# A change to a kernel

A Trainium2 kernel in raw Bass. Each change is traced through the code before it is run; then its result is given, and at the end why.

## The inputs

From the reference program:

~~~python
kernel_name = 'mk_adaln_d1_jaxref_r8_6d157e'
~~~

The reference program's inputs, by name, type and shape:

~~~text
L0_attn_x: float32 [2, 1024, 128]
L0_attn_Wk: float32 [128, 128]
L0_attn_Wq: float32 [128, 128]
L0_attn_Wv: float32 [128, 128]
L0_attn_Wo: float32 [128, 128]
L0_attn_bo: float32 [128]
L0_attn_kln_w: float32 [8]
L0_attn_kln_b: float32 [8]
L0_attn_qln_w: float32 [8]
L0_attn_qln_b: float32 [8]
L0_ffn_router_w: float32 [128, 8]
L0_ffn_w1: float32 [8, 128, 512]
L0_ffn_b1: float32 [8, 512]
L0_ffn_w2: float32 [8, 512, 128]
L0_ffn_b2: float32 [8, 128]
L0_c: float32 [2, 128]
L0_wmod: float32 [128, 768]
~~~

## The kernel

This version passes the check below. Parts that the changes do not touch are left out, as marked.

~~~python
from contextlib import ExitStack
import concourse.bass as bass
from concourse import mybir
F32 = mybir.dt.float32
BF16 = mybir.dt.bfloat16
I32 = mybir.dt.int32
U32 = mybir.dt.uint32
ALU = mybir.AluOpType
ACT = mybir.ActivationFunctionType
AX = mybir.AxisListType
P = 128
EPS = 1e-5
NEG = -1e30
FAR = 1e6
Q_PART = [0, 0, 1, 0, 2, 1]
K_PART = [0, 1, 0, 2, 0, 1]
TERMS = len(Q_PART)
SAFE = 64.0
BF16_ONES = 1.0 + 0x3F80 / 2.0 ** 23
def adaln_block(nc, x, Wk, Wq, Wv, Wo, bo, kln_w, kln_b, qln_w, qln_b,
                router_w, w1, b1, w2, b2, c, wmod, out):
    B, T, D = x.shape
    HD = kln_w.shape[0]
    H = D // HD
    E = router_w.shape[1]
    F = w1.shape[2]
    FC = F // P
    NT = T // P
    TT = B * NT
    CAP = B * T // E
    NS = E * CAP
    SPE = CAP // P
    NP = H // 2
    SCALE = 1.0 / float(HD) ** 0.5
    XW = D + 4
    assert D == P and HD == 8 and E == 8 and NT == 8 and T * 4 == 8 * 512
    KM = TERMS * HD
    ON_POOL = 2 * (Q_PART.count(2) + K_PART.count(2) + K_PART.count(1))
    STACK_DMAS = [4 * TERMS - ON_POOL, 4 * TERMS]
    ALL_QUERIES = [[(0, 0, 4)], [(0, 4, 4)], [(1, 1, 3), (3, 3, 1)], [(1, 4, 4)],
                   [(2, 2, 2), (6, 6, 2)], [(2, 4, 4)], [(3, 4, 4)], [(4, 4, 4)], [(5, 5, 3), (7, 7, 1)]]
    FIRST_HALF = [[(0, 0, 4)], [(1, 1, 3), (3, 3, 1)], [(2, 2, 2)]]
    SECOND_HALF = [[(0, 4, 4)], [(1, 4, 4)], [(2, 4, 4)], [(3, 4, 4)], [(4, 4, 4)], [(5, 5, 3), (7, 7, 1)],
                   [(6, 6, 2)]]
    ROUNDS = ([(0, p, ALL_QUERIES, 0, NT) for p in range(NP)]
              + [(1, p, FIRST_HALF, 0, NT // 2) for p in range(NP)]
              + [(1, p, SECOND_HALF, NT // 2, NT // 2) for p in range(NP)])
    NR = len(ROUNDS)
    NU = [len(r[2]) for r in ROUNDS]
    FIRST = [sum(NU[:r]) for r in range(NR + 1)]
    WHERE = [(r, u) for r in range(NR) for u in range(NU[r])]
    TOTAL = len(WHERE)
    TOKEN_UNIT = {9: 4, 3: 1, 7: 5}
    def masked(n):
        r, u = WHERE[n]
        return any(j == i0 for j, i0, _ in ROUNDS[r][2][u])
    def width(n):
        r, u = WHERE[n]
        return sum(count for _, _, count in ROUNDS[r][2][u]) * P
    STAGES = TT // 4
    STEPS = ["turn", "project", "modulate", "turn_h", "logits", "counts"]
    ORDER = [(0, "turn"), (1, "turn"), (0, "project"), (0, "modulate"), (0, "turn_h"), (0, "logits"),
             (0, "counts"), (1, "project"), (1, "modulate"), (1, "turn_h"), (1, "logits"), (1, "counts"),
             (2, "turn"), (2, "project"), (2, "modulate"), (2, "turn_h"), (2, "logits"), (2, "counts")]
    ORDER += [(3, step) for step in STEPS]
    ON_PE = [step for step in ORDER if step[1] != "modulate"]
    SIDE = {(0, 2): ("parts", 0), (0, 6): ("parts", 1), (1, 2): ("parts", 2), (1, 6): ("parts", 3),
            (2, 2): ("rows", 0), (3, 2): ("bias", 0), (3, 6): ("bias", 1)}
    for item, at in zip(ORDER, ((9, 0), (16, 0), (16, 1), (16, 2), (17, 2), (17, 4), (18, 0), (18, 3), (19, 0),
                                (19, 4), (19, 6), (20, 2), (20, 5), (21, 0), (21, 1), (22, 1), (22, 3), (22, 5))):
        SIDE[at] = item
    assert B == 2 and NT == 8 and STAGES == 4 and len(set(SIDE)) == len(SIDE)
    ROUTER_EXP = {(18, 1): 0, (20, 3): 1, (23, 0): 2}
    SCATTERS = {18: 3, 19: 1, 20: 3, 21: 1, 22: 2, 23: 2}
    UNITS = [(half, e) for half in range(SPE) for e in range(E)]
    GROUP = E // 2
    NY = 4
    assert SPE == 2
    xs_dram = nc.dram_tensor("dispatched", [NS, XW], F32, kind="Internal").ap()
    xl_dram = nc.dram_tensor("dispatched_last", [NS, XW], F32, kind="Internal").ap()
    out_rows = out.rearrange("b t d -> (b t) d")
    with ExitStack() as ctx:
        def sb(name, shape, dt=F32):
            return ctx.enter_context(nc.sbuf_tensor(name, shape, dt))
        def ps(name, shape):
            return ctx.enter_context(nc.psum_tensor(name, shape, F32))
        def sem(name):
            return ctx.enter_context(nc.semaphore(name))
# ... lines 89 to 99 left out
        zeros = sb("zeros", [P, XW * SPE])
        epsc = sb("epsc", [P, 1])
        warm = sb("warm", [P, 1])
        xt = sb("xt", [P, TT, D])
        wst = sb("wst", [P, 2, D])
        wmean = sb("wmean", [P, 2 * H])
# ... lines 106 to 131 left out
        bst = sb("bst", [P, NT, 6])
        mv = sb("mv", [P, NT, 2])
        nw = sb("nw", [P, 4, NT])
        xn = sb("xn", [P, NT, D])
        hT = sb("hT", [P, T])
        sq = sb("sq", [P, 2, 512])
        var = sb("var", [P, 4, 64])
        std = sb("std", [P, 256])
        rstd = sb("rstd", [P, 256])
        qkn = sb("qkn", [P, NT, 2, D])
        qkf = sb("qkf", [P, 2, 512])
# ... lines 143 to 152 left out
        NPB = 4
# ... lines 154 to 171 left out
            "p (s e w) -> p s e w", s=SPE, e=E)
        back = sb("back", [P, SPE, E], U32)
        none = sb("none", [P, SPE, E])
        few = sb("few", [1, 2, E])
        late = sb("late", [1, 1], I32)
        xeT = sb("xeT", [P, 2, P])
        hid = qkn[:, :, :, :].rearrange("p t a d -> p (t a d)")[:, 0:2 * FC * P].rearrange("p (b f c) -> p b f c", b=2, f=FC)
        ye = sb("ye", [P, NY, D])
        yw = gsign[:, :, :, :].rearrange("p b i d -> p (b i) d")
        b2b = xn
        l_small = sem("l_small")
        l_wm = sem("l_wm")
        l_x = [sem(f"l_x{b}") for b in range(B)]
        l_qkv = sem("l_qkv")
        l_late = sem("l_late")
        l_ffn = sem("l_ffn")
        l_b2 = sem("l_b2")
        k_pool = sem("k_pool")
        c_T = sem("c_T")
        c_cp = sem("c_cp")
        c_exp = sem("c_exp")
        c_silu = sem("c_silu")
        c_mod = sem("c_mod")
        c_modc = sem("c_modc")
        w_qk = sem("w_qk")
# ... lines 197 to 200 left out
        n_std = sem("n_std")
        n_f = sem("n_f")
        n_a = sem("n_a")
        n_xn = sem("n_xn")
        n_T = sem("n_T")
        n_h = sem("n_h")
# ... lines 207 to 209 left out
        q_sq = sem("q_sq")
        q_var = sem("q_var")
        q_std = sem("q_std")
        q_n = sem("q_n")
        q_T = sem("q_T")
        q_f = sem("q_f")
# ... lines 216 to 218 left out
        k_st = [sem(f"k_st{b}") for b in range(B)]
        c_ep = sem("c_ep")
        k_qz = sem("k_qz")
        c_mc = sem("c_mc")
# ... lines 223 to 271 left out
        K_POOL = 4
        block = ctx.enter_context(nc.Block())
        def read_flag(engine, word, name):
            register = engine.alloc_register(name)
            engine.reg_load(register, word[0:1, 0:1])
            return engine.snap(register)
        def stack_part(engine, b, part, placed, sides=(0, 1)):
            for a in sides:
                order = (Q_PART, K_PART)[a]
                for g in range(2):
                    for n in range(TERMS):
                        if order[n] == part:
                            at = 64 * g + HD * n
                            engine.dma_start(stack[b][at:at + HD, a, :, :],
                                             parts[64 * g:64 * g + 64, a, part, :]).then_inc(placed, 16)
        @block.sync
        def _(sp):
            sp.dma_start(crow[:, :], c).then_inc(l_small, 16)
            sp.dma_start(xt[:, 0:NT, :], x[0].rearrange("(t p) d -> p t d", p=P)).then_inc(l_x[0], 16)
            for n, v in enumerate((qln_w, qln_b, kln_w, kln_b)):
                sp.dma_start(lnr[n:n + 1, :], v.rearrange("(a s) -> a s", a=1)).then_inc(l_small, 16)
            sp.dma_start(b1r[:, :], b1).then_inc(l_small, 16)
            sp.dma_start(wm[:, :], wmod).then_inc(l_wm, 16)
            for n, w in enumerate((Wq, Wk)):
                sp.dma_start(wst[:, n, :], w).then_inc(l_qkv, 16)
            sp.dma_start(wv[:, :], Wv).then_inc(l_qkv, 16)
            for n, v in enumerate((qln_w, qln_b, kln_w, kln_b)):
                sp.dma_start(lnb[:, n, :], v.rearrange("(a s) -> a s", a=1)).then_inc(l_late, 16)
            for b in range(1, B):
                sp.dma_start(xt[:, b * NT:(b + 1) * NT, :],
                             x[b].rearrange("(t p) d -> p t d", p=P)).then_inc(l_x[b], 16)
            sp.dma_start(wo[:, :], Wo).then_inc(l_late, 16)
            sp.dma_start(bob[:, :], bo.partition_broadcast(P)).then_inc(l_late, 16)
            sp.dma_start(rw[:, :], router_w).then_inc(l_late, 16)
            def stack_shift(b):
                sp.wait_ge(m_p, 3 * (b + 1))
                for g in range(2):
                    for n in range(3):
                        at = 64 * g + KM + n
                        sp.dma_start(stack[b][at:at + 1, 0, :, :],
                                     mparts[NP * g:NP * g + NP, n, :]).then_inc(m_d[b], 16)
            sp.wait_ge(k_st[0], 1)
            sp.wait_ge(q_r, 3)
# ... lines 315 to 340 left out
            def write_result(r):
                sp.wait_ge(t_v, ORDER.index((r, "project")) + 1)
                b, t0 = divmod(4 * r, NT)
                sp.dma_start(out[b].rearrange("(t p) d -> p t d", p=P)[:, t0:t0 + 4, :],
                             xt[:, 4 * r:4 * r + 4, :]).then_inc(f_o, 16)
            def read_rows(rows, into, half, done):
                for g in range(2):
                    experts = slice(GROUP * g, GROUP * (g + 1))
                    sp.dma_start(into[:, half, experts, :], rows.rearrange(
                        "(e s p) w -> p s e w", s=SPE, p=P)[:, half, experts, :]).then_inc(done[2 * half + g], 16)
# ... lines 351 to 369 left out
        def _(pool):
            chain = [0]
            def link(ins):
                chain[0] += 1
                ins.then_inc(g_ch, 1)
                pool.wait_ge(g_ch, chain[0])
            def fill_stack(b):
                for a, value in enumerate((0.0, BF16_ONES)):
                    ins = nc.gpsimd.memset(stack[b][:, a, :, :].rearrange("p h t -> p (h t)").bitcast(F32), value)
                ins.then_inc(k_st[b], 1)
# ... lines 380 to 403 left out
            def third_parts():
                for n in range(4):
                    half, a = divmod(n, 2)
                    pool.wait_ge(q_2, n + 1)
                    nc.gpsimd.tensor_tensor(parts[:, a, 2, 512 * half:512 * half + 512], res[:, n % 2, :],
                                            parts[:, a, 1, 512 * half:512 * half + 512],
                                            ALU.subtract).then_inc(q_3, 1)
            def scatter(t):
                stage = t // 4
                if t % 4 == 0:
                    pool.wait_ge(t_v, ORDER.index((stage, "counts")) + 1)
                nc.gpsimd.indirect_dma_start(
                    out=(xl_dram if stage == STAGES - 1 else xs_dram)[:, :],
                    out_offset=bass.IndirectOffsetOnAxis(ap=slot[:, t:t + 1], axis=0),
                    in_=h2[:, t % NT, :], in_offset=None, bounds_check=NS - 1,
                    oob_is_err=False).then_inc(d_d[stage], 16)
            def mask_units():
                sent = 0
                for n in range(TOTAL):
                    r, u = WHERE[n]
                    if masked(n):
                        pool.wait_ge(s_exp, n + 1)
                        at = 0
                        for j, i0, count in ROUNDS[r][2][u]:
                            if j == i0:
                                v = pbuf[n % NPB][:, :, at:at + P]
                                ins = nc.gpsimd.affine_select(
                                    out=v, in_=v, compare_op=ALU.is_ge, fill=0.0, base=0,
                                    pattern=[[0, 2], [1, P]], channel_multiplier=-1)
                            at += count * P
                        ins.then_inc(s_mask, 1)
                    if u == NU[r] - 1 and r in SCATTERS:
# ... lines 436 to 454 left out
                        ap=back[:, half, e:e + 1], axis=0),
                    in_=ye[:, n % NY, :], in_offset=None, bounds_check=B * T - 1,
                    oob_is_err=False, compute_op=ALU.add).then_inc(y_d[n % NY], 16)
        @block.scalar
        def _(act):
            act.wait_ge(c_cp, 1)
            nc.scalar.activation(silu[:, 0, :], cT[:, :], ACT.Exp, scale=-1.0).then_inc(c_exp, 1)
            def token_std(count, tiles):
                act.wait_ge(n_mv, count)
                nc.scalar.activation(nw[:, 0, tiles], mv[:, tiles, 1], ACT.Sqrt, bias=epsc[:, :]).then_inc(n_std, 1)
            act.wait_ge(c_ep, 1)
            nc.scalar.activation(warm[:, :], epsc[:, :], ACT.Sqrt).then_inc(a_ch, 1)
            token_std(1, slice(0, NT))
            act.wait_ge(c_modc, 1)
            def router_exp(stage):
                act.wait_ge(t_l, stage + 1)
                tiles = slice(4 * (stage % 2), 4 * (stage % 2) + 4)
                nc.scalar.activation(rt[:, 1, tiles, :], rt[:, 0, tiles, :], ACT.Exp).then_inc(t_e, 1)
            def modulate(b, half, src):
                act.wait_ge(n_T, 2 * b + half + 1)
                if b:
                    act.wait_ge(q_mm, 4)
                    act.wait_ge(v_mm, 2)
                nc.scalar.activation(hT[:, 512 * half:512 * half + 512], src[:, :], ACT.Identity,
                                     bias=modc[:, 0, b:b + 1], scale=modc[:, 1, b:b + 1]).then_inc(n_h, 1)
            def squares(b):
                for n in range(4):
                    act.wait_ge(q_mm, 4 * b + n + 1)
                    if 4 * b + n >= 2:
                        act.wait_ge(q_var, 4 * b + n - 1)
                    nc.scalar.activation(sq[:, n % 2, :], psS[n // 2][:, n % 2, :],
                                         ACT.Square).then_inc(q_sq, 1)
                act.wait_ge(q_var, 4 * b + 4)
                act.wait_ge(c_ep, 1)
                if b:
                    act.wait_ge(q_n, 4)
                nc.scalar.activation(std[:, :], var[:, :, :].rearrange("p a c -> p (a c)"), ACT.Sqrt,
                                     bias=epsc[:, :], scale=1.0 / HD).then_inc(q_std, 1)
            def copy_v(b, src):
                for n in range(2):
                    act.wait_ge(v_mm, 2 * b + n + 1)
                    t0 = b * NT + 4 * n
                    nc.scalar.activation(v9[:, t0:t0 + 4, :, 0:HD],
                                         src[n][:, :].rearrange("p (t h s) -> p t h s", t=4, h=H),
                                         ACT.Copy).then_inc(v_cp, 1)
            def second(n):
                half, a = divmod(n, 2)
                act.wait_ge(q_r, n + 1)
                nc.scalar.activation(parts[:, a, 1, 512 * half:512 * half + 512], res[:, n % 2, :],
                                     ACT.Copy).then_inc(q_2, 1)
            for half in range(2):
                modulate(0, half, (psN, psM)[half])
            token_std(2, slice(0, NT))
            squares(0)
            copy_v(0, psO)
            act.wait_ge(n_f, 1)
            act.wait_ge(n_T, 2)
            for t in range(NT):
                ins = nc.scalar.activation(xn[:, t, :], xt[:, NT + t, :], ACT.Identity, bias=nw[:, 1, t:t + 1],
                                           scale=nw[:, 3, t:t + 1])
                if t % 4 == 3:
                    ins.then_inc(n_a, 1)
            for n in range(4):
                act.wait_ge(q_T, n + 1)
                if n >= 2:
                    act.wait_ge(q_r, n - 1)
                a = n % 2
                nc.scalar.activation(qkf[:, n % 2, :], (psN, psM)[n % 2][:, :], ACT.Identity,
                                     bias=lncol[:, 2 * a + 1:2 * a + 2],
                                     scale=lncol[:, 2 * a:2 * a + 1]).then_inc(q_f, 1)
                if n >= 1:
                    second(n - 1)
                if n == 3:
                    modulate(1, 0, psO[0])
            second(3)
            modulate(1, 1, psO[1])
            act.wait_ge(c_bs, 1)
            nc.scalar.activation(bsum[:, 4:6], bsum[:, 2:4], ACT.Sqrt).then_inc(c_bq, 1)
            squares(1)
            copy_v(1, (psN, psM))
            act.wait_ge(c_mr, 1)
            for b in range(B):
                ins = nc.scalar.activation(modr[:, b, :, :].rearrange("p a d -> p (a d)"), psO[b][:, :], ACT.Copy)
            ins.then_inc(c_mc, 1)
            for n in range(TOTAL):
                w = width(n)
                act.wait_ge(s_mm, n + 1)
                if n >= NPB:
                    act.wait_ge(s_pv, n - NPB + 1)
                nc.scalar.activation(pbuf[n % NPB][:, :, 0:w], psS[n % 2][:, :, 0:w], ACT.Exp).then_inc(s_exp, 1)
                if WHERE[n] in ROUTER_EXP:
                    router_exp(ROUTER_EXP[WHERE[n]])
            act.wait_ge(a_ch, 1)
            nc.scalar.activation(warm[:, :], epsc[:, :], ACT.Sqrt).then_inc(a_ch, 1)
            token_std(3, slice(4, NT))
            act.wait_ge(a_ch, 2)
            nc.scalar.activation(warm[:, :], epsc[:, :], ACT.Exp).then_inc(a_ch, 1)
            router_exp(STAGES - 1)
            for n, (half, e) in enumerate(UNITS):
                act.wait_ge(x_i, n // GROUP + 1)
                if n >= NY:
                    act.wait_ge(y_cp, n - NY + 1)
                nc.scalar.activation(yw[:, n % NY, :], modr[:, 0, 3, :], ACT.Copy,
                                     scale=xe[:, half, e, D + 1:D + 2]).then_inc(w_a, 1)
                act.wait_ge(h_mm, 2 * n + 1)
                if n >= 2:
                    act.wait_ge(y_mm, n - 1)
                for f in range(2):
                    ins = nc.scalar.activation(hid[:, n % 2, f, :], psS[n % 2][:, 0, P * f:P * f + P], ACT.Relu,
                                               bias=b1c[:, f, e:e + 1])
                ins.then_inc(h_a, 1)
        @block.vector
        def _(dve):
            chain = [0]
            V = nc.vector
            def link(ins):
                chain[0] += 1
                ins.then_inc(v_ch, 1)
                dve.wait_ge(v_ch, chain[0])
            def rsqrt(v, scale, a, y, t, r):
                link(V.tensor_scalar(a, v, scale, EPS, ALU.mult, ALU.add))
                link(V.tensor_scalar(t.bitcast(I32), a.bitcast(I32), 1, None, ALU.arith_shift_right))
                link(V.tensor_scalar(y.bitcast(I32), t.bitcast(I32), -1.0, float(0x5f3759df), ALU.mult, ALU.add))
                for i in range(3):
                    link(V.tensor_tensor(t, y, y, ALU.mult))
                    link(V.scalar_tensor_tensor(out=t, in0=a, scalar=-0.5, in1=t, op0=ALU.mult, op1=ALU.mult))
                    link(V.scalar_tensor_tensor(out=(r if i == 2 else y), in0=t, scalar=1.5, in1=y,
                                                op0=ALU.add, op1=ALU.mult))
            def tile_stats(src, tiles):
                for t in tiles:
                    ins = V.bn_stats(bst[:, t, :], src(t))
                link(ins)
            def tile_moments(tiles):
                for t in tiles:
                    ins = V.bn_aggr(mv[:, t, :], bst[:, t, :])
                return ins
            def tile_rstd(tiles, count):
                tile_moments(tiles).then_inc(n_mv, 1)
                dve.wait_ge(n_std, count)
                link(V.reciprocal(nw[:, 3, tiles.start:tiles.stop], nw[:, 0, tiles.start:tiles.stop]))
            def tile_rsqrt(t0, t1):
                link(tile_moments(range(t0, t1)))
                rsqrt(mv[:, t0:t1, 1], 1.0, *(nw[:, i, t0:t1] for i in range(4)))
            def normalised(b, half):
                for t in range(4 * half, 4 * half + 4):
                    ins = V.tensor_scalar(xn[:, t, :], xt[:, b * NT + t, :], mv[:, t, 0:1], nw[:, 3, t:t + 1],
                                          ALU.subtract, ALU.mult)
                ins.then_inc(n_xn, 1)
            V.memset(epsc[:, :], EPS).then_inc(c_ep, 1)
            for b in range(2):
                V.memset(psO[b][:, :], 0.0)
            dve.wait_ge(c_T, 1)
            V.tensor_copy(cT[:, :], psM[:, 0:B]).then_inc(c_cp, 1)
            V.tensor_copy(lnT[:, :], psM[0:HD, 4:8])
            V.tensor_copy(b1c[:, :, :].rearrange("p c e -> p (c e)"), psM[:, 32:32 + FC * E]).then_inc(c_cp, 1)
            dve.wait_ge(l_x[0], 16)
            tile_stats(lambda t: xt[:, t, :], range(NT))
            dve.wait_ge(c_exp, 1)
            link(V.tensor_scalar(silu[:, 1, :], silu[:, 0, :], 1.0, None, ALU.add))
            link(V.reciprocal(silu[:, 2, :], silu[:, 1, :]))
            V.tensor_tensor(sT[:, :], cT[:, :], silu[:, 2, :], ALU.mult).then_inc(c_silu, 1)
            tile_rstd(range(NT), 1)
            normalised(0, 0)
            normalised(0, 1)
            dve.wait_ge(c_mod, 1)
            V.tensor_copy(modc[:, 0, :], psM[:, 64:64 + B])
            V.tensor_scalar(modc[:, 1, :], psM[:, 64 + B:64 + 2 * B], 1.0, None, ALU.add)
            V.tensor_scalar(lncol[:, 0:2], psM[:, 72:74], SCALE, None, ALU.mult)
            V.tensor_copy(lncol[:, 2:4], psM[:, 74:76]).then_inc(c_modc, 1)
            dve.wait_ge(l_qkv, 48)
            link(V.tensor_reduce(wmean[:, :], wst[:, :, :].rearrange("p a (h s) -> p (a h) s", s=HD), AX.X, ALU.add))
            link(V.scalar_tensor_tensor(
                out=wcen[:, :, :].rearrange("p a (h s) -> p (a h) s", s=HD),
                in0=wmean[:, :].rearrange("p (h o) -> p h o", o=1).to_broadcast([P, 2 * H, HD]),
                scalar=-1.0 / HD, in1=wst[:, :, :].rearrange("p a (h s) -> p (a h) s", s=HD),
                op0=ALU.mult, op1=ALU.add))
            for a in range(2):
                ins = V.tensor_copy(wqk[:, a, :].rearrange("k (g s p) -> k g s p", g=2, s=HD),
                                    wcen[:, a, :].rearrange("k (p g s) -> k g s p", g=2, s=HD))
            ins.then_inc(w_qk, 1)
            dve.wait_ge(l_x[1], 16)
            dve.wait_ge(n_xn, 2)
            tile_stats(lambda t: xt[:, NT + t, :], range(NT))
            tile_moments(range(NT)).then_inc(n_mv, 1)
            dve.wait_ge(n_std, 2)
            link(V.reciprocal(nw[:, 3, :], nw[:, 0, :]))
            V.scalar_tensor_tensor(out=nw[:, 1, :], in0=mv[:, :, 0], scalar=-1.0, in1=nw[:, 3, :],
                                   op0=ALU.mult, op1=ALU.mult).then_inc(n_f, 1)
            def sums(b):
                for n in range(4):
                    dve.wait_ge(q_sq, 4 * b + n + 1)
                    V.tensor_reduce(var[:, n, :].rearrange("p (c h) -> p c h", h=NP),
                                    sq[:, n % 2, :].rearrange("p (c s h) -> p c h s", s=HD, h=NP),
                                    AX.X, ALU.add).then_inc(q_var, 1)
                dve.wait_ge(q_std, b + 1)
                link(V.reciprocal(rstd[:, :], std[:, :]))
            def scaled(n, src):
                V.tensor_tensor(
                    qkn[:, 2 * n:2 * n + 2, :, :].rearrange("p t a (g s h) -> p (t a g) s h", g=2, s=HD),
                    src.rearrange("p (c s h) -> p c s h", s=HD, h=NP),
                    rstd[:, 64 * n:64 * n + 64].rearrange("p (c o h) -> p c o h", o=1, h=NP).to_broadcast(
                        [P, 8, HD, NP]), ALU.mult).then_inc(q_n, 1)
            sums(0)
            for n in range(4):
                scaled(n, psS[n // 2][:, n % 2, :])
            for n in range(4):
                half, a = divmod(n, 2)
                dve.wait_ge(q_f, n + 1)
                first = parts[:, a, 0, 512 * half:512 * half + 512]
                link(V.tensor_copy(first, qkf[:, n % 2, :]))
                if n >= 2:
                    dve.wait_ge(q_3, n - 1)
                V.tensor_tensor(res[:, n % 2, :], qkf[:, n % 2, :], first, ALU.subtract).then_inc(q_r, 1)
            dve.wait_ge(l_late, 16 * 7)
            w_, b_ = lnb[:, 0:4:2, :], lnb[:, 1:4:2, :]
# ... lines 670 to 698 left out
            def split(n):
# ... lines 700 to 710 left out
                link(V.tensor_copy(first, qkf[:, n % 2, :]))
                link(V.tensor_tensor(res[:, n % 2, :], qkf[:, n % 2, :], first, ALU.subtract))
                link(V.tensor_copy(second, res[:, n % 2, :]))
                V.tensor_tensor(third, res[:, n % 2, :], second, ALU.subtract).then_inc(b_3, 1)
            def mod_rows():
                dve.wait_ge(c_mc, 1)
# ... lines 717 to 739 left out
            def add_bias(b):
                dve.wait_ge(c_modc, 2)
                xs = xt[:, b * NT:(b + 1) * NT, :]
                link(V.tensor_tensor(xs, xs, bog[:, b:b + 1, :].to_broadcast([P, NT, D]), ALU.add))
            def lay_q(r):
                b, p, _, t0, count = ROUNDS[r]
                if r == 0:
                    dve.wait_ge(k_qz, 1)
                if p == 0 and t0 == 0:
                    dve.wait_ge(st_d[b], 16 * STACK_DMAS[b])
                    dve.wait_ge(st_g, 16 * ON_POOL)
                if r >= 2:
                    dve.wait_ge(s_mm, FIRST[r - 1])
                cols = slice(t0 * P, (t0 + count) * P)
                V.tensor_copy(qz[0:64, r % 2, 0, cols], stack[b][0:64, 0, p, cols])
                V.tensor_copy(qz[64:128, r % 2, 1, cols], stack[b][64:128, 0, p, cols]).then_inc(q_z, 1)
            m_chain = [0]
            def m_link(ins):
                m_chain[0] += 1
                ins.then_inc(m_ch, 1)
                dve.wait_ge(m_ch, m_chain[0])
            def maxima(b):
# ... lines 762 to 765 left out
                for i in range(NT):
                    for h in range(H):
# ... lines 768 to 773 left out
                        V.tensor_tensor_reduce(out=mtmp[:, 0:w],
                                               in0=psS[m % 2][:, :, :].rearrange("p a c -> p (a c)")[:, 0:w],
                                               in1=mask[:, T - w:T], scale=1.0, scalar=-3e38,
                                               op0=ALU.add, op1=ALU.max,
                                               accum_out=mx[:, i, g * NP + p:g * NP + p + 1]).then_inc(m_rd, 1)
# ... lines 779 to 795 left out
                dve.wait_ge(m_p, 3 * b + 2)
                V.tensor_tensor(mparts[:, 2, :], mres[:, :], mparts[:, 1, :], ALU.subtract).then_inc(m_p, 1)
                dve.wait_ge(m_d[b], 16 * 6)
            def copy_sums(r):
                t0, count = ROUNDS[r][3:]
                cols = slice(t0 // 2 * P, (t0 + count) // 2 * P)
                dve.wait_ge(s_pv, FIRST[r + 1])
                if r >= 2:
                    dve.wait_ge(o_mm, r - 1)
                V.tensor_copy(ots[:, r % 2, cols], psO[r % 2][:, cols]).then_inc(o_cp, 1)
            def divide(r):
                b, p, _, t0, count = ROUNDS[r]
# ... lines 808 to 819 left out
            def router(stage, step):
# ... lines 821 to 838 left out
                if step == "modulate":
# ... lines 840 to 849 left out
                    link(V.memset(h2[:, tiles, D:XW], 0.0))
                    V.tensor_scalar(h2[:, tiles, D], tokid[:, t0:t0 + 4], 1.0, None, ALU.add).then_inc(t_v, 1)
                if step == "logits":
                    lg = psM[:, 0:4 * E].rearrange("p (t e) -> p t e", e=E)
                    link(V.tensor_reduce(ro[:, 0, tiles], lg, AX.X, ALU.max))
                    V.tensor_tensor(rt[:, 0, tiles, :], lg,
                                    ro[:, 0, tiles].rearrange("p (t o) -> p t o", o=1).to_broadcast([P, 4, E]),
                                    ALU.subtract).then_inc(t_l, 1)
                    dve.wait_ge(t_l, stage + 1)
                    link(V.scalar_tensor_tensor(out=rt[:, 2, tiles, :], in0=rt[:, 0, tiles, :], scalar=0.0,
# ... lines 860 to 892 left out
            def add_last(group):
                half, g = divmod(group, 2)
                experts = slice(GROUP * g, GROUP * (g + 1))
                dve.wait_ge(x_l[group], 16)
                V.tensor_tensor(xe[:, half, experts, :], xe[:, half, experts, :], xl[:, half, experts, :],
                                ALU.add).then_inc(x_s[half], 1)
                dve.wait_ge(x_s[half], g + 1)
            def number(group):
                half, g = divmod(group, 2)
                experts = slice(GROUP * g, GROUP * (g + 1))
                dve.wait_ge(x_d[group], 16)
                if half == 1:
                    add_last(group)
                V.tensor_scalar(none[:, half, experts], xe[:, half, experts, D], 0.0, FAR, ALU.is_le,
                                ALU.mult).then_inc(x_n, 1)
                dve.wait_ge(x_n, group + 1)
                V.scalar_tensor_tensor(out=back[:, half, experts], in0=xe[:, half, experts, D], scalar=-1.0,
                                       in1=none[:, half, experts], op0=ALU.add, op1=ALU.max).then_inc(x_i, 1)
            def take(n):
                dve.wait_ge(x_T, n + 1)
                if n >= 2:
                    dve.wait_ge(h_mm, 2 * (n - 1))
                V.tensor_copy(xeT[:, n % 2, :], psO[n % 2][:, 0:P]).then_inc(x_cp, 1)
# ... lines 916 to 921 left out
            def side(r, units):
                for u in units:
                    kind, k = SIDE.get((r, u), (None, 0))
                    if kind == "parts":
                        split(k)
                    elif kind == "rows":
                        mod_rows()
                    elif kind == "bias":
                        add_bias(k)
                    elif kind is not None:
                        router(kind, k)
# ... lines 933 to 966 left out
            def finish(n):
                half, e = UNITS[n]
                dve.wait_ge(y_mm, n + 1)
                if n == 0:
                    dve.wait_ge(l_b2, 16)
                if n >= NY:
                    dve.wait_ge(y_d[n % NY], 16 * (n // NY))
                link(V.tensor_tensor(ye[:, n % NY, :], (psN, psM)[n % 2][:, 0:D], b2b[:, e, :], ALU.add))
                V.tensor_tensor(ye[:, n % NY, :], ye[:, n % NY, :], yw[:, n % NY, :], ALU.mult).then_inc(y_cp, 1)
            def factor(n):
                half, e = UNITS[n]
                dve.wait_ge(w_a, n + 1)
                link(V.scalar_tensor_tensor(out=yw[:, n % NY, :], in0=modr[:, 1, 3, :],
                                            scalar=xe[:, half, e, D + 2:D + 3], in1=yw[:, n % NY, :],
                                            op0=ALU.mult, op1=ALU.add))
# ... lines 982 to 998 left out
        def _(pe):
            T_ = nc.tensor
# ... lines 1001 to 1007 left out
            ins.then_inc(c_T, 1)
            pe.wait_ge(c_silu, 1)
            pe.wait_ge(c_cp, 2)
            pe.wait_ge(l_wm, 16)
            for a in range(2):
                T_.matmul(psM[:, 64 + B * a:64 + B * a + B], wm[:, D * a:D * a + D], sT[:, :], start=True, stop=True)
            T_.matmul(psM[:, 72:76], e8[:, :], lnT[:, :], start=True, stop=True).then_inc(c_mod, 1)
            pe.wait_ge(n_xn, 1)
            for t in range(4):
                ins = T_.transpose(psN[:, P * t:P * t + P], xn[:, t, :], ident[:, :])
            ins.then_inc(n_T, 1)
            pe.wait_ge(c_modc, 1)
            pe.wait_ge(n_xn, 2)
            for t in range(4):
                ins = T_.transpose(psM[:, P * t:P * t + P], xn[:, 4 + t, :], ident[:, :])
            ins.then_inc(n_T, 1)
            def project_qk(dst, t0):
                for t in range(2):
                    at = (t0 + t) * P
                    ins = T_.matmul(dst[:, 256 * t:256 * t + 256], hT[:, at:at + P],
                                    wqk[:, :, :].rearrange("p a d -> p (a d)"), start=True, stop=True)
                return ins
            def project_v(dst, t0):
                for t in range(4):
                    at = (t0 + t) * P
                    ins = T_.matmul(dst[:, P * t:P * t + P], hT[:, at:at + P], wv[:, :], start=True, stop=True)
                return ins
            def transpose_qk(dst, half, a):
                for t in range(4):
                    ins = T_.transpose(dst[:, P * t:P * t + P], qkn[:, 4 * half + t, a, :], ident[:, :])
                return ins
# ... lines 1039 to 1042 left out
                    project_qk(psS[n // 2][:, n % 2, :], 2 * n).then_inc(q_mm, 1)
            for half in range(2):
                project_v(psO[half], 4 * half).then_inc(v_mm, 1)
            for n in range(4):
                half, a = divmod(n, 2)
                pe.wait_ge(q_n, 2 * half + 2)
                if n < 2:
                    pe.wait_ge(n_h, n + 1)
                else:
                    pe.wait_ge(q_f, n - 1)
                transpose_qk((psN, psM)[n % 2], half, a).then_inc(q_T, 1)
            for half in range(2):
                pe.wait_ge(n_a, half + 1)
                pe.wait_ge(v_cp, half + 1)
                for t in range(4):
                    ins = T_.transpose(psO[half][:, P * t:P * t + P], xn[:, 4 * half + t, :], ident[:, :])
                ins.then_inc(n_T, 1)
            pe.wait_ge(q_n, 4)
            for half in range(2):
                pe.wait_ge(n_h, 3 + half)
                for n in range(2 * half, 2 * half + 2):
                    project_qk(psS[n // 2][:, n % 2, :], 2 * n).then_inc(q_mm, 1)
            for half in range(2):
                pe.wait_ge(q_f, 3 + half)
                project_v((psN, psM)[half], 4 * half).then_inc(v_mm, 1)
# ... lines 1068 to 1071 left out
            def transpose_parts(n):
                half, a = divmod(n, 2)
                pe.wait_ge(q_n, 4 + 2 * half + 2)
                if n == 0:
                    pe.wait_ge(v_cp, 4)
                else:
                    pe.wait_ge(b_v, n)
                transpose_qk(psM, half, a).then_inc(b_pe, 1)
            def maxima(b):
                pe.wait_ge(st_d[b], 16 * STACK_DMAS[b])
                pe.wait_ge(st_g, 16 * ON_POOL)
                if b == 0:
                    pe.wait_ge(q_n, 8)
                else:
                    pe.wait_ge(s_exp, FIRST[NP])
# ... lines 1087 to 1113 left out
            def scores(n):
                r, u = WHERE[n]
                b, p, units = ROUNDS[r][:3]
                if n < 2:
                    pe.wait_ge(q_n, 8)
                else:
                    pe.wait_ge(s_exp, n - 1)
                if u == 0:
                    pe.wait_ge(q_z, r + 1)
                at = 0
                for j, i0, cnt in units[u]:
                    w = cnt * P
                    for g in range(2):
                        ins = T_.matmul(psS[n % 2][:, g, at:at + w], stack[b][:, 1, p, j * P:j * P + P],
                                        qz[:, r % 2, g, i0 * P:i0 * P + w], start=True, stop=True)
                    at += w
                ins.then_inc(s_mm, 1)
            def values(n):
# ... lines 1132 to 1136 left out
                if u == 0:
# ... lines 1138 to 1140 left out
                    if r >= 2:
                        pe.wait_ge(o_cp, r - 1)
                at = 0
                for j, i0, cnt in units[u]:
                    for par in range(2):
# ... lines 1146 to 1149 left out
                        for g in range(2):
                            r0 = 64 * par + 32 * g
                            src = pbuf[n % NPB][:, g, :].rearrange("p (t c) -> p t c", c=P)
                            a0 = at // P + tiles[0] - i0
                            dst = psO[r % 2][r0:r0 + HD + 1, tiles[0] // 2 * P:(tiles[0] // 2 + k) * P]
                            ins = T_.matmul(dst, v9[:, b * NT + j, 2 * p + g, :],
                                            src[:, a0:a0 + 2 * k - 1:2, :],
                                            start=(u == 0), stop=(u == len(units) - 1), skip_group_check=True,
                                            tile_position=(0, r0))
                    at += cnt * P
                ins.then_inc(s_pv, 1)
            def to_tokens(n):
                pe.wait_ge(o_cp, n + 1)
                if n == 0:
                    pe.wait_ge(v_cp, 4)
                else:
                    pe.wait_ge(o_n, n)
                t0, count = ROUNDS[n][3:]
                for i in range(t0 // 2, (t0 + count) // 2):
                    ins = T_.transpose(psN[:, P * i:P * i + P], ots[:, n % 2, P * i:P * i + P], ident[:, :])
                ins.then_inc(o_mm, 1)
            def router(stage, step):
# ... lines 1172 to 1174 left out
                h0 = 4 * (stage % 2)
                index = ORDER.index((stage, step))
                if index:
                    pe.wait_ge(t_v, index)
# ... lines 1179 to 1219 left out
            def rows_T(n):
                half, e = UNITS[n]
                pe.wait_ge(x_i, n // GROUP + 1)
                if n < 2:
                    pe.wait_ge(o_cp, NR)
                else:
                    pe.wait_ge(x_cp, n - 1)
                T_.transpose(psO[n % 2][:, 0:P], xe[:, half, e, 0:D], ident[:, :]).then_inc(x_T, 1)
# ... lines 1228 to 1278 left out
            def outputs(n):
                e = UNITS[n][1]
                pe.wait_ge(h_a, n + 1)
                pe.wait_ge(h_v, n + 1)
                if n < 2:
                    pe.wait_ge(t_v, len(ORDER))
                else:
                    pe.wait_ge(y_cp, n - 1)
                for f in range(FC):
                    ins = T_.matmul((psN, psM)[n % 2][:, 0:D], hid[:, n % 2, f, :], w2s[:, e, D * f:D * f + D],
                                    start=(f == 0), stop=(f == FC - 1))
                ins.then_inc(y_mm, 1)
# ... lines 1291 to 1298 left out
_INS = ["L0_attn_x", "L0_attn_Wk", "L0_attn_Wq", "L0_attn_Wv", "L0_attn_Wo", "L0_attn_bo", "L0_attn_kln_w",
        "L0_attn_kln_b", "L0_attn_qln_w", "L0_attn_qln_b", "L0_ffn_router_w", "L0_ffn_w1", "L0_ffn_b1",
        "L0_ffn_w2", "L0_ffn_b2", "L0_c", "L0_wmod"]
def kernel(**inputs):
# ... lines 1303 to 1308 left out
    for name in _INS:
        a = _np.ascontiguousarray(inputs[name])
        arrays[f"in_{name}"] = a
        args.append(nc.dram_tensor(f"in_{name}", a.shape, _mybir.dt.from_np(a.dtype), kind="ExternalInput").ap())
    shape = inputs["L0_attn_x"].shape
    args.append(nc.dram_tensor("out_0", shape, _mybir.dt.float32, kind="ExternalOutput").ap())
# ... lines 1315 to 1318 left out
~~~

## The check

Each version is built for the chip and then run in the instruction-level simulator with its race detector on. The run must end, and the outputs must be finite and agree with the reference within bounds. A version can fail by a data race, a semaphore race, a deadlock, NaN or inf, wrong values, a read of memory that it has not written, or a refusal by the build. The simulator fills memory that was never written with NaN and refuses most reads of bytes that still belong to an earlier tile.

## Change 1, to the kernel above

~~~diff
--- before.py
+++ after.py
@@ -66,11 +66,11 @@
     ON_PE = [step for step in ORDER if step[1] != "modulate"]
     SIDE = {(0, 2): ("parts", 0), (0, 6): ("parts", 1), (1, 2): ("parts", 2), (1, 6): ("parts", 3),
             (2, 2): ("rows", 0), (3, 2): ("bias", 0), (3, 6): ("bias", 1)}
-    for item, at in zip(ORDER, ((9, 0), (16, 0), (16, 1), (16, 2), (17, 2), (17, 4), (18, 0), (18, 3), (19, 0),
-                                (19, 4), (19, 6), (20, 2), (20, 5), (21, 0), (21, 1), (22, 1), (22, 3), (22, 5))):
+    for item, at in zip(ORDER, ((9, 0), (15, 0), (15, 2), (16, 0), (16, 6), (17, 1), (17, 3), (18, 0), (18, 1),
+                                (19, 1), (19, 3), (19, 6), (20, 2), (20, 4), (21, 0), (21, 6), (22, 1), (22, 4))):
         SIDE[at] = item
     assert B == 2 and NT == 8 and STAGES == 4 and len(set(SIDE)) == len(SIDE)
-    ROUTER_EXP = {(18, 1): 0, (20, 3): 1, (23, 0): 2}
+    ROUTER_EXP = {(17, 5): 0, (20, 0): 1, (22, 5): 2}
     SCATTERS = {18: 3, 19: 1, 20: 3, 21: 1, 22: 2, 23: 2}
     UNITS = [(half, e) for half in range(SPE) for e in range(E)]
     GROUP = E // 2
@@ -181,7 +181,8 @@
         b2b = xn
         l_small = sem("l_small")
         l_wm = sem("l_wm")
-        l_x = [sem(f"l_x{b}") for b in range(B)]
+        l_x0 = [sem(f"l_x0_{half}") for half in range(2)]
+        l_x1 = sem("l_x1")
         l_qkv = sem("l_qkv")
         l_late = sem("l_late")
         l_ffn = sem("l_ffn")
@@ -287,7 +288,10 @@
         @block.sync
         def _(sp):
             sp.dma_start(crow[:, :], c).then_inc(l_small, 16)
-            sp.dma_start(xt[:, 0:NT, :], x[0].rearrange("(t p) d -> p t d", p=P)).then_inc(l_x[0], 16)
+            for half in range(2):
+                tiles = slice(4 * half, 4 * half + 4)
+                sp.dma_start(xt[:, tiles, :],
+                             x[0].rearrange("(t p) d -> p t d", p=P)[:, tiles, :]).then_inc(l_x0[half], 16)
             for n, v in enumerate((qln_w, qln_b, kln_w, kln_b)):
                 sp.dma_start(lnr[n:n + 1, :], v.rearrange("(a s) -> a s", a=1)).then_inc(l_small, 16)
             sp.dma_start(b1r[:, :], b1).then_inc(l_small, 16)
@@ -299,7 +303,7 @@
                 sp.dma_start(lnb[:, n, :], v.rearrange("(a s) -> a s", a=1)).then_inc(l_late, 16)
             for b in range(1, B):
                 sp.dma_start(xt[:, b * NT:(b + 1) * NT, :],
-                             x[b].rearrange("(t p) d -> p t d", p=P)).then_inc(l_x[b], 16)
+                             x[b].rearrange("(t p) d -> p t d", p=P)).then_inc(l_x1, 16)
             sp.dma_start(wo[:, :], Wo).then_inc(l_late, 16)
             sp.dma_start(bob[:, :], bo.partition_broadcast(P)).then_inc(l_late, 16)
             sp.dma_start(rw[:, :], router_w).then_inc(l_late, 16)
@@ -464,7 +468,14 @@
                 nc.scalar.activation(nw[:, 0, tiles], mv[:, tiles, 1], ACT.Sqrt, bias=epsc[:, :]).then_inc(n_std, 1)
             act.wait_ge(c_ep, 1)
             nc.scalar.activation(warm[:, :], epsc[:, :], ACT.Sqrt).then_inc(a_ch, 1)
+            def normalise(b, half):
+                act.wait_ge(n_f, b + 1)
+                for t in range(4 * half, 4 * half + 4):
+                    ins = nc.scalar.activation(xn[:, t, :], xt[:, b * NT + t, :], ACT.Identity,
+                                               bias=nw[:, 1, t:t + 1], scale=nw[:, 3, t:t + 1])
+                ins.then_inc(n_a, 1)
             token_std(1, slice(0, NT))
+            normalise(0, 1)
             act.wait_ge(c_modc, 1)
             def router_exp(stage):
                 act.wait_ge(t_l, stage + 1)
@@ -484,12 +495,15 @@
                         act.wait_ge(q_var, 4 * b + n - 1)
                     nc.scalar.activation(sq[:, n % 2, :], psS[n // 2][:, n % 2, :],
                                          ACT.Square).then_inc(q_sq, 1)
-                act.wait_ge(q_var, 4 * b + 4)
-                act.wait_ge(c_ep, 1)
-                if b:
-                    act.wait_ge(q_n, 4)
-                nc.scalar.activation(std[:, :], var[:, :, :].rearrange("p a c -> p (a c)"), ACT.Sqrt,
-                                     bias=epsc[:, :], scale=1.0 / HD).then_inc(q_std, 1)
+                for half in range(2):
+                    act.wait_ge(q_var, 4 * b + 2 * half + 2)
+                    if half == 0:
+                        act.wait_ge(c_ep, 1)
+                        if b:
+                            act.wait_ge(q_n, 4)
+                    nc.scalar.activation(std[:, 128 * half:128 * half + 128],
+                                         var[:, 2 * half:2 * half + 2, :].rearrange("p a c -> p (a c)"), ACT.Sqrt,
+                                         bias=epsc[:, :], scale=1.0 / HD).then_inc(q_std, 1)
             def copy_v(b, src):
                 for n in range(2):
                     act.wait_ge(v_mm, 2 * b + n + 1)
@@ -507,13 +521,9 @@
             token_std(2, slice(0, NT))
             squares(0)
             copy_v(0, psO)
-            act.wait_ge(n_f, 1)
             act.wait_ge(n_T, 2)
-            for t in range(NT):
-                ins = nc.scalar.activation(xn[:, t, :], xt[:, NT + t, :], ACT.Identity, bias=nw[:, 1, t:t + 1],
-                                           scale=nw[:, 3, t:t + 1])
-                if t % 4 == 3:
-                    ins.then_inc(n_a, 1)
+            normalise(1, 0)
+            normalise(1, 1)
             for n in range(4):
                 act.wait_ge(q_T, n + 1)
                 if n >= 2:
@@ -595,11 +605,9 @@
             def tile_rsqrt(t0, t1):
                 link(tile_moments(range(t0, t1)))
                 rsqrt(mv[:, t0:t1, 1], 1.0, *(nw[:, i, t0:t1] for i in range(4)))
-            def normalised(b, half):
-                for t in range(4 * half, 4 * half + 4):
-                    ins = V.tensor_scalar(xn[:, t, :], xt[:, b * NT + t, :], mv[:, t, 0:1], nw[:, 3, t:t + 1],
-                                          ALU.subtract, ALU.mult)
-                ins.then_inc(n_xn, 1)
+            def offsets():
+                V.scalar_tensor_tensor(out=nw[:, 1, :], in0=mv[:, :, 0], scalar=-1.0, in1=nw[:, 3, :],
+                                       op0=ALU.mult, op1=ALU.mult).then_inc(n_f, 1)
             V.memset(epsc[:, :], EPS).then_inc(c_ep, 1)
             for b in range(2):
                 V.memset(psO[b][:, :], 0.0)
@@ -607,15 +615,19 @@
             V.tensor_copy(cT[:, :], psM[:, 0:B]).then_inc(c_cp, 1)
             V.tensor_copy(lnT[:, :], psM[0:HD, 4:8])
             V.tensor_copy(b1c[:, :, :].rearrange("p c e -> p (c e)"), psM[:, 32:32 + FC * E]).then_inc(c_cp, 1)
-            dve.wait_ge(l_x[0], 16)
-            tile_stats(lambda t: xt[:, t, :], range(NT))
+            for half in range(2):
+                dve.wait_ge(l_x0[half], 16)
+                tile_stats(lambda t: xt[:, t, :], range(4 * half, 4 * half + 4))
             dve.wait_ge(c_exp, 1)
             link(V.tensor_scalar(silu[:, 1, :], silu[:, 0, :], 1.0, None, ALU.add))
             link(V.reciprocal(silu[:, 2, :], silu[:, 1, :]))
             V.tensor_tensor(sT[:, :], cT[:, :], silu[:, 2, :], ALU.mult).then_inc(c_silu, 1)
             tile_rstd(range(NT), 1)
-            normalised(0, 0)
-            normalised(0, 1)
+            offsets()
+            for t in range(4):
+                ins = V.tensor_scalar(xn[:, t, :], xt[:, t, :], mv[:, t, 0:1], nw[:, 3, t:t + 1],
+                                      ALU.subtract, ALU.mult)
+            ins.then_inc(n_xn, 1)
             dve.wait_ge(c_mod, 1)
             V.tensor_copy(modc[:, 0, :], psM[:, 64:64 + B])
             V.tensor_scalar(modc[:, 1, :], psM[:, 64 + B:64 + 2 * B], 1.0, None, ALU.add)
@@ -632,22 +644,24 @@
                 ins = V.tensor_copy(wqk[:, a, :].rearrange("k (g s p) -> k g s p", g=2, s=HD),
                                     wcen[:, a, :].rearrange("k (p g s) -> k g s p", g=2, s=HD))
             ins.then_inc(w_qk, 1)
-            dve.wait_ge(l_x[1], 16)
-            dve.wait_ge(n_xn, 2)
+            dve.wait_ge(l_x1, 16)
+            dve.wait_ge(n_xn, 1)
+            dve.wait_ge(n_a, 1)
             tile_stats(lambda t: xt[:, NT + t, :], range(NT))
             tile_moments(range(NT)).then_inc(n_mv, 1)
             dve.wait_ge(n_std, 2)
             link(V.reciprocal(nw[:, 3, :], nw[:, 0, :]))
-            V.scalar_tensor_tensor(out=nw[:, 1, :], in0=mv[:, :, 0], scalar=-1.0, in1=nw[:, 3, :],
-                                   op0=ALU.mult, op1=ALU.mult).then_inc(n_f, 1)
+            offsets()
             def sums(b):
                 for n in range(4):
                     dve.wait_ge(q_sq, 4 * b + n + 1)
                     V.tensor_reduce(var[:, n, :].rearrange("p (c h) -> p c h", h=NP),
                                     sq[:, n % 2, :].rearrange("p (c s h) -> p c h s", s=HD, h=NP),
                                     AX.X, ALU.add).then_inc(q_var, 1)
-                dve.wait_ge(q_std, b + 1)
-                link(V.reciprocal(rstd[:, :], std[:, :]))
+                for half in range(2):
+                    dve.wait_ge(q_std, 2 * b + half + 1)
+                    cols = slice(128 * half, 128 * half + 128)
+                    link(V.reciprocal(rstd[:, cols], std[:, cols]))
             def scaled(n, src):
                 V.tensor_tensor(
                     qkn[:, 2 * n:2 * n + 2, :, :].rearrange("p t a (g s h) -> p (t a g) s h", g=2, s=HD),
@@ -1017,7 +1031,7 @@
                 ins = T_.transpose(psN[:, P * t:P * t + P], xn[:, t, :], ident[:, :])
             ins.then_inc(n_T, 1)
             pe.wait_ge(c_modc, 1)
-            pe.wait_ge(n_xn, 2)
+            pe.wait_ge(n_a, 1)
             for t in range(4):
                 ins = T_.transpose(psM[:, P * t:P * t + P], xn[:, 4 + t, :], ident[:, :])
             ins.then_inc(n_T, 1)
@@ -1052,7 +1066,7 @@
                     pe.wait_ge(q_f, n - 1)
                 transpose_qk((psN, psM)[n % 2], half, a).then_inc(q_T, 1)
             for half in range(2):
-                pe.wait_ge(n_a, half + 1)
+                pe.wait_ge(n_a, half + 2)
                 pe.wait_ge(v_cp, half + 1)
                 for t in range(4):
                     ins = T_.transpose(psO[half][:, P * t:P * t + P], xn[:, 4 * half + t, :], ident[:, :])
~~~

### Trace

1. The diff, hunk by hunk.
   - SIDE places and ROUTER_EXP keys move: router steps on PE and DVE, ACT's `router_exp`, psM, `t_v`, `t_l`, `t_e`.
   - `l_x` becomes `l_x0[0..1]` and `l_x1`.
   - Batch 0's x load becomes two DMAs into `xt` tiles 0-3 and 4-7; batch 1's load counts on `l_x1`.
   - ACT gains `normalise`; `normalise(0, 1)` writes `xn` tiles 4-7 and raises `n_a`.
   - `squares` writes `std` in two halves, with two `q_std` increments per batch.
   - Batch 1's ACT normalisation becomes two calls.
   - DVE: `normalised` goes and `offsets` comes; statistics run by halves; only tiles 0-3 are normalised there; batch 1 waits `n_xn` 1 and `n_a` 1; `rstd` is made in halves.
   - PE: `n_xn` 2 becomes `n_a` 1, and `half + 1` becomes `half + 2`.

2. Are the new places real units? H = 128/8 = 16 and NP = 8. Rounds 0-7 have 9 units, 8-15 have 3, 16-23 have 7. (15,0) and (15,2) lie in 0..2; (16,6), (19,6), (21,6) lie in 0..6. The 18 places rise lexicographically, so ORDER is kept, and none meets the seven fixed keys, which lie in rounds 0-3. `zip` consumes 18 items: 6 + 6 + 6, with stage 3 appended to ORDER afterwards. The ROUTER_EXP keys (17,5), (20,0), (22,5) all exist in WHERE, so all three calls are made.

3. Is the data there at the earlier places? Stages 0 and 1 are batch 0, rounds 0-7. Stage 1's turn at (15,0) and stage 0's project at (15,2) come seven rounds after round 7. Stage 2 is the first half of batch 1, rounds 8-15; its turn at (20,2) comes over four rounds after round 15. The exact lines of `divide` and `router` are partly left out, but the distances are ample.

4. Can ACT's `act.wait_ge(t_l, stage + 1)` block for ever? Logits are at (17,1), (19,3), (22,1) and the exps at (17,5), (20,0), (22,5). The distance in units is 4, then 7-3+0 = 4, then 4. Before it was (17,4) to (18,1) = 4, (19,6) to (20,3) = 4, (22,3) to (23,0) = 4. ACT needs DVE's logits, whose PE step is placed four units back, so this direction keeps its margin exactly.

5. The other direction: does DVE's counts step wait for `t_e` ahead of an exp that has not run? Counts to exp is now (17,3) to (17,5) = 2, (19,6) to (20,0) = 1, (22,4) to (22,5) = 1. Before: 1, 1, 2. The lag stays at one or two. One pair crosses a round: exp (20,0) needs `q_z` 21, hence `lay_q(20)`. The buffers permit it during round 19, since `lay_q(20)` waits only `s_mm` at `FIRST[19]`, the end of round 18. The driving loop of DVE and the counts step are left out, so the order between `lay_q(20)` and `side` at (19,6) is not visible. The earlier pair (22,5) to (23,0) also crossed a round. That shows a crossing pair existed, but does not prove this one; a residual risk remains.

6. Pool: `scatter(t)` with t = 0 runs at the end of round 18 and waits `t_v` 7, from counts at (17,3). t = 4 runs at the end of round 20, waiting `t_v` 12 from (19,6). t = 8 runs at the end of round 22, waiting `t_v` 18 from (22,4). Each is earlier than its scatter. Stage 2's modulate reuses `h2` tiles 0-3 at (21,0); stage 0's last scatter is issued at the end of round 19. The wait guarding that reuse is in left-out lines.

7. Loads. `l_x0[0]` and `l_x0[1]` each receive 16 from one DMA and are each awaited at 16. The Trainium skill says that only the full 16 means all data landed and warns about two DMAs in flight sharing a semaphore; here they have one each. `bn_stats` on tiles 0-3 follows the first wait, on 4-7 the second. Batch 1: the loop `range(1, 2)` gives one DMA, `l_x1` = 16. No printed line retains `l_x`.

8. ACT's `normalise(0, 1)`: who writes its inputs? DVE raises `n_mv` 1, ACT takes the square root into `nw[:, 0]` and raises `n_std` 1, and DVE links the reciprocal into `nw[:, 3]`. `offsets()` then writes `nw[:, 1]` as -mean * rstd with `n_f` 1. ACT waits `n_f` 1, so both operands are complete. `xt` tiles 4-7 reach ACT through DVE's earlier `l_x0[1]` wait. The formula x*rstd - mean*rstd equals (x-mean)*rstd. Identity takes per-partition SBUF bias and scale, which the Trainium skill describes as `func(scale * in + bias)`.

9. Does this early wait form a cycle? ACT needs `n_f` 1, which DVE reaches after `c_exp` (ACT's first instruction) and `n_std` 1 (just issued by ACT). PE's `c_mod` needs `c_silu`, raised before `tile_rstd`. DVE writes `xn` 0-3 meanwhile, disjoint from ACT's 4-7. PE transposes tiles 0-3 after `n_xn` 1 and 4-7 after `c_modc` 1 and `n_a` 1. `c_modc` still protects psM columns 64-75. No cycle.

10. Are batch 0's statistics overwritten under a reader? DVE waits `n_xn` 1 (its own read of `mv`, `nw[:, 3]`) and `n_a` 1 (ACT's reads of `nw[:, 1]` and `nw[:, 3]`) before the new `mv`, reciprocal and offsets. ACT's read of `mv` ended by `n_std` 1. ACT's next write of `nw[:, 0]` waits `n_mv` 2, after DVE's linked reciprocal. Closed.

11. Batch 1's `xn`: ACT waits `n_T` 2, so both sets of transposes have finished reading; then `n_f` 2 from the second `offsets()`. `n_a` runs 1, 2, 3. PE waits 0+2 = 2 and 1+2 = 3, matching tiles 0-3 and 4-7. With the old values the first batch-1 transpose would have passed early; the last hunk covers that. Only ACT raises `n_a`, only DVE `n_f`.

12. `std` halves. b = 0: waits `q_var` 2 and 4, giving `q_std` 1 and 2; DVE waits 1 and 2. b = 1: waits `q_var` 6 and 8, giving `q_std` 3 and 4; DVE waits 3 and 4. `var[:, 0:2]` and `var[:, 2:4]` flatten to 128 columns each, as `std` does. DVE may reduce `var[:, 2]` while ACT reads 0-1: disjoint. Reuse of `std` in b = 1 waits `q_n` 4, after both reciprocals and all `scaled`. Reuse of `var` needs `q_sq` 5, whose wait chain in `squares(1)` follows: is ACT's read of `var` by the second half finished? ScalarE is strict FIFO and that square follows it, completing after it. `rstd` reads by `scaled` are finished by `q_n` 4, which precedes `q_std` 3. `scaled(n)` follows both linked reciprocals.

13. Weighing. The riskiest new printed access is ACT's read of `nw` 1 and 3 beside DVE's batch 1 rewrite, closed by `dve.wait_ge(n_a, 1)`. The renumbering of `n_a` and `q_std` agrees on all sides. The only open point is the router placement, above all (19,6) to (20,0), where a hang would be the form; nothing printed shows one. The forecast is a pass.

Verdict before the run: it passes the check (chance of passing: 84 in 100).

### Result

The version passed the check.

## Why change 1 passed

A near version failed with a semaphore race:

~~~text
SemaphoreRace: DVE (I-1282) waits for semaphore $102 l_x0 >= 16, which can be met by SP (I-53) (incremented it to 16) and also by SP (I-54) (incremented it to 32): on hardware the wait may pass after either.
~~~

From that version to this one:

~~~diff
--- before.py
+++ after.py
@@ -182,5 +182,6 @@
         l_small = sem("l_small")
         l_wm = sem("l_wm")
-        l_x = [sem(f"l_x{b}") for b in range(B)]
+        l_x0 = [sem(f"l_x0_{half}") for half in range(2)]
+        l_x1 = sem("l_x1")
         l_qkv = sem("l_qkv")
         l_late = sem("l_late")
@@ -288,7 +289,8 @@
         def _(sp):
             sp.dma_start(crow[:, :], c).then_inc(l_small, 16)
-            for t0 in (0, NT // 2):
-                sp.dma_start(xt[:, t0:t0 + NT // 2, :],
-                             x[0].rearrange("(t p) d -> p t d", p=P)[:, t0:t0 + NT // 2, :]).then_inc(l_x[0], 16)
+            for half in range(2):
+                tiles = slice(4 * half, 4 * half + 4)
+                sp.dma_start(xt[:, tiles, :],
+                             x[0].rearrange("(t p) d -> p t d", p=P)[:, tiles, :]).then_inc(l_x0[half], 16)
             for n, v in enumerate((qln_w, qln_b, kln_w, kln_b)):
                 sp.dma_start(lnr[n:n + 1, :], v.rearrange("(a s) -> a s", a=1)).then_inc(l_small, 16)
@@ -302,5 +304,5 @@
             for b in range(1, B):
                 sp.dma_start(xt[:, b * NT:(b + 1) * NT, :],
-                             x[b].rearrange("(t p) d -> p t d", p=P)).then_inc(l_x[b], 16)
+                             x[b].rearrange("(t p) d -> p t d", p=P)).then_inc(l_x1, 16)
             sp.dma_start(wo[:, :], Wo).then_inc(l_late, 16)
             sp.dma_start(bob[:, :], bo.partition_broadcast(P)).then_inc(l_late, 16)
@@ -615,5 +617,5 @@
             V.tensor_copy(b1c[:, :, :].rearrange("p c e -> p (c e)"), psM[:, 32:32 + FC * E]).then_inc(c_cp, 1)
             for half in range(2):
-                dve.wait_ge(l_x[0], 16 * (half + 1))
+                dve.wait_ge(l_x0[half], 16)
                 tile_stats(lambda t: xt[:, t, :], range(4 * half, 4 * half + 4))
             dve.wait_ge(c_exp, 1)
@@ -643,5 +645,5 @@
                                     wcen[:, a, :].rearrange("k (p g s) -> k g s p", g=2, s=HD))
             ins.then_inc(w_qk, 1)
-            dve.wait_ge(l_x[1], 16)
+            dve.wait_ge(l_x1, 16)
             dve.wait_ge(n_xn, 1)
             dve.wait_ge(n_a, 1)
~~~

The place most easily broken is the split load of batch 0. `for half in range(2)` issues two DMAs from SP into `xt` with no wait between them. DVE must read tiles 0-3 while the second may still be in flight.

The line that keeps it right is `.then_inc(l_x0[half], 16)`, matched by `dve.wait_ge(l_x0[half], 16)`. Each semaphore has one DMA, so 16 has one meaning.

The near version counted both DMAs on `l_x[0]` and waited `16 * (half + 1)`. Its message says the wait for 16 "can be met by SP (I-53)" and "also by SP (I-54)". That first wait guards `bn_stats` on tiles 0-3. The rule is in the message. The Trainium skill's DMA page agrees: two DMAs in flight on one semaphore can fill the count together before the first has landed, so where the first is awaited alone, each needs its own. Whether the near version reads stale data on a chip was not tried.

The other new hand-offs also hold. `dve.wait_ge(n_a, 1)` keeps batch 1's `mv` and `nw` writes behind ACT's `normalise(0, 1)`. PE's `half + 2` matches `n_a` 2 and 3. `q_std` is awaited at 1 and 2, then at 3 and 4.

The trace in hindsight. The forecast was right. Step 7 decided it: one DMA per semaphore, each awaited at its full 16, with the shared-semaphore hazard named. Steps 10 and 11 close the early ACT normalisation, and the recounts in steps 2, 4, 5 and 6 agree with the code.

Step 3 miscounts: round 15 is eight rounds after round 7, with seven whole rounds between. Step 2's "appended to ORDER afterwards" is false if read as after the `zip`: `ORDER += [(3, step) for step in STEPS]` runs before it, and `zip` stops at 18 because only 18 places are given. Neither slip changes the forecast. Step 12's argument on `var` reuse holds, but a more direct one is there. It rests on ScalarE being "strict FIFO", while DVE's own `dve.wait_ge(q_std, 2 * b + half + 1)`, reaching 2 in `sums(0)`, already orders ACT's reads before batch 1's sums.

Steps 3, 5 and 6 rested partly on left-out lines of `router`, `divide` and the driving loops. The pass settles, for the check, step 5's doubt about a hang at (19,6) to (20,0) and step 6's about `h2` reuse.

To carry over. When one DMA load is split so that a consumer can start on the first piece, check that each piece in flight has its own semaphore awaited at its full 16. A shared semaphore at 16 does not say which piece landed; only 32 says that both have.
